# A change to a kernel

A Trainium2 kernel in raw Bass. Each change is traced through the code before it is run; then its result is given, and at the end why.

## The kernel

This version passes the check below.

~~~python
from contextlib import ExitStack
import concourse.bass as bass
from concourse import mybir
from concourse.alu_op_type import AluOpType as ALU
F32 = mybir.dt.float32
F32R = mybir.dt.float32r
I32 = mybir.dt.int32
ACT = mybir.ActivationFunctionType
P = 128
TILES = 4
HALVES = 2
ROWS = 8
RING = 8
COVER = {"cols": 1.0, "zt": 1.0, "h1": 0.25, "h2": 0.25, "y": 0.25}
COVER_STAGE = 2.5
LEAD = 7
SLOTS = 32
QUAD = 4
BANK = 512
HOT = 5
def build(nc, dense_t, ids, hot_ids, tables, hot_tables, w1, b1, w2, b2, w3, out):
    nf = len(tables)
    nh = len(hot_tables)
    feats = nf + nh + 1
    batch = dense_t.shape[1]
    n_super = TILES * P
    n_half = n_super // HALVES
    tiles_half = TILES // HALVES
    supers = batch // n_super
    groups = P // QUAD
    assert n_super // QUAD == P and batch % n_super == 0 and 2 * n_half == BANK
    pairs = feats * (feats - 1) // 2
    kz = 117
    n_kz = pairs // kz
    assert kz * n_kz == pairs
    d1, d2 = w1.shape[1], w2.shape[1]
    m1, m2 = d1 // P, d2 // P
    hot_rows = hot_tables[0].shape[0]
    kh = hot_rows // ROWS
    assert kh <= P and all(t.shape[0] == hot_rows for t in hot_tables)
    turn_groups = [list(range(f, min(f + 4, nf))) for f in range(0, nf, 4)]
    n_turn = len(turn_groups)
    fills_half = nh + tiles_half * n_turn
    per_fill = BANK // (QUAD * feats)
    n_gram = groups // per_fill
    assert n_gram * per_fill == groups
    gram_half = tiles_half * n_gram
    groups_half = tiles_half * groups
    pair_start = [q * feats - q * (q + 1) // 2 for q in range(feats)]
    col_groups = [list(range(q, min(q + 4, feats - 1))) for q in range(0, feats - 1, 4)]
    n_cols = len(col_groups)
    tail = ([("cols", g) for g in range(n_cols)] + [("zt", k) for k in range(n_kz)]
            + [("h1", m) for m in range(m1)] + [("h2", m) for m in range(m2)] + [("y", 0)])
    tail_count = {kind: len([1 for key in tail if key[0] == kind]) for kind in ("cols", "zt", "h1", "h2", "y")}
    tail_bank = {key: j % 2 for j, key in enumerate(tail)}
    tail_nth = {key: j // 2 for j, key in enumerate(tail)}
    tail_per = [len([j for j in range(len(tail)) if j % 2 == b]) for b in range(2)]
    parts = {"cols": 1, "zt": 1, "h1": n_kz + 1, "h2": m1, "y": 1}
    tail_steps = [("tail", key, part) for key in tail for part in range(parts[key[0]])]
    items = HALVES * nh
    chunks = items * ROWS
    assert items % 2 == 0 and nh >= 5
    def chunk_steps(at):
        step = [("chunk", at)]
        if (at + LEAD - 1) % (2 * ROWS) == 0:
            step.append(("ids", (at + LEAD) // (2 * ROWS)))
        return step
    early = 2 * ROWS
    first_steps = [("ids", 0)] + [step for at in range(early) for step in chunk_steps(at)]
    def plan(first, last):
        steps = []
        for half in range(HALVES):
            tail_half = [] if first and half == 0 else [(*step, half) for step in tail_steps]
            turns = [[("turn", half * tiles_half + k, g) for g in range(n_turn)] for k in range(tiles_half)]
            n = nh * ROWS - early
            tail_at = [0.0]
            for _, key, part, *_ in tail_half:
                ends = part == parts[key[0]] - 1 and key[1] == tail_count[key[0]] - 1
                tail_at.append(tail_at[-1] + (COVER_STAGE if ends else COVER[key[0]]))
            scale = 1.1 * n / tail_at[-1] if tail_half else 0
            turn_at = [(i * (n // ROWS) // n_turn + 1) * ROWS - 1 for i in range(n_turn)]
            for i in range(n):
                steps += [step for step, at in zip(tail_half, tail_at) if i - 1 < at * scale <= i]
                steps += chunk_steps(half * nh * ROWS + early + i)
                steps += [turn for turn, at in zip(turns[0], turn_at) if at == i]
            steps += [step for step, at in zip(tail_half, tail_at) if at * scale > n - 1]
            assert len([s for s in steps if s[0] == "tail" and s[3] == half]) == len(tail_half)
            m = half * gram_half
            for i in range(n_gram):
                steps += turns[1][i * n_turn // n_gram:(i + 1) * n_turn // n_gram]
                steps.append(("gram", m + i))
            m += n_gram
            at = (half + 1) * nh * ROWS
            for i in range(n_gram):
                steps.append(("gram", m + i))
                if half == 0 or not last:
                    for c in range(i * early // n_gram, (i + 1) * early // n_gram):
                        steps += chunk_steps(at + c)
            steps.append(("xt free",))
        return [step for step in steps if not last or step != ("ids", items // 2)]
    fill_steps = [("hot", s[1] // ROWS) if s[0] == "chunk" else s for s in first_steps + plan(True, True)
                  if s[0] == "turn" or (s[0] == "chunk" and s[1] % ROWS == 0)]
    fill_no = {step: n for n, step in enumerate(fill_steps)}
    fills = len(fill_steps)
    assert fills == HALVES * fills_half
    with ExitStack() as ctx:
        def sb(name, shape, dt=F32):
            return ctx.enter_context(nc.sbuf_tensor(name, shape, dt))
        def psum(name, shape):
            return ctx.enter_context(nc.psum_tensor(name, shape, F32))
        def sem(name):
            return ctx.enter_context(nc.semaphore(name))
        ident = sb("ident", [P, P])
        ids_sb = [sb(f"ids_sb{k}", [P, nf], I32) for k in range(TILES)]
        raw = [sb(f"raw{k}", [P, nf, P]) for k in range(TILES)]
        xt = sb("xt", [P, n_half, SLOTS])
        dense_sb = sb("dense_sb", [P, batch])
        hot_hi = sb("hot_hi", [P, nh, ROWS, P], F32R)
        hot_lo = sb("hot_lo", [P, nh, ROWS, P], F32R)
        ids_row = sb("ids_row", [nh, batch], F32R)
        pick = sb("pick", [nh, nh, P], F32R)
        row_no = sb("row_no", [P, ROWS])
        onehot = sb("onehot", [P, RING, n_half], F32R)
        gram = sb("gram", [P, groups_half, feats])
        z = sb("z", [P, QUAD, pairs])
        zt_hi = sb("zt_hi", [P, n_kz, n_half], F32R)
        zt_lo = sb("zt_lo", [P, n_kz, n_half], F32R)
        h1 = sb("h1", [P, m1, n_half])
        h1_hi = sb("h1_hi", [P, m1, n_half], F32R)
        h1_lo = sb("h1_lo", [P, m1, n_half], F32R)
        h2 = sb("h2", [P, m2, n_half])
        w1z_hi = sb("w1z_hi", [P, n_kz, d1], F32R)
        w1z_lo = sb("w1z_lo", [P, n_kz, d1], F32R)
        w1d_sb = sb("w1d_sb", [P, d1])
        w2_hi = sb("w2_hi", [P, m1, d2], F32R)
        w2_lo = sb("w2_lo", [P, m1, d2], F32R)
        w3_sb = sb("w3_sb", [P, m2])
        b1_sb = sb("b1_sb", [P, m1])
        b2_sb = sb("b2_sb", [P, m2])
        hot_in = [buf[0:kh, n * ROWS:(n + 1) * ROWS, :].rearrange("p a b -> p (a b)")
                  for buf, count in ((raw[3], 2), (raw[2], 2), (raw[1], 2)) for n in range(count)]
        assert len(hot_in) >= nh
        ids_row_in = xt[0:nh, :, :].rearrange("j b f -> j (b f)")[:, 0:batch].bitcast(I32)
        w1z_in = gram[:, :, :].rearrange("p g q -> p (g q)")[0:kz, 0:n_kz * d1]
        w2_in = z[:, :, :].rearrange("p s c -> p (s c)")[:, 0:m1 * d2]
        pick_in = z[0:nh, :, :].rearrange("j s c -> j (s c)")[:, 0:nh * P]
        x_ps = [psum(f"x_ps{b}", [P, BANK]) for b in range(3)]
        ids_ps = psum("ids_ps", [P, 2, n_half])
        gram_ps = [psum(f"gram_ps{b}", [P, BANK]) for b in range(2)]
        tail_ps = [psum(f"tail_ps{b}", [P, BANK]) for b in range(2)]
        slots_opened = sem("slots_opened")
        slot_ids_opened = sem("slot_ids_opened")
        ids_opened = sem("ids_opened")
        stages_opened = sem("stages_opened")
        ids_in = [sem(f"ids_in{k}") for k in range(TILES)]
        rows_in = [[sem(f"rows_in{k}_{g}") for g in range(n_turn)] for k in range(TILES)]
        hot_landed = [sem(f"hot_landed{j}") for j in range(nh)]
        ids_row_landed = sem("ids_row_landed")
        dense_in = sem("dense_in")
        weights_in = sem("weights_in")
        weights_rounded = sem("weights_rounded")
        weights_split = sem("weights_split")
        zt_rounded = sem("zt_rounded")
        h1_rounded = sem("h1_rounded")
        h1_split = sem("h1_split")
        ident_ready = sem("ident_ready")
        consts_ready = sem("consts_ready")
        hot_rounded = sem("hot_rounded")
        hot_split = sem("hot_split")
        ids_row_ready = sem("ids_row_ready")
        xt_cleared = sem("xt_cleared")
        ids_full = sem("ids_full")
        chunk_ready = sem("chunk_ready")
        chunk_used = sem("chunk_used")
        turn_full = [sem(f"turn_full{k}") for k in range(TILES)]
        x_copied = sem("x_copied")
        dense_copied = sem("dense_copied")
        gram_full = sem("gram_full")
        gram_act = sem("gram_act")
        gram_dve = sem("gram_dve")
        tail_full = {kind: sem(f"{kind}_full") for kind in tail_count}
        tail_copied = [sem(f"tail_copied{b}") for b in range(2)]
        y_stored = sem("y_stored")
        block = ctx.enter_context(nc.Block())
        def reach(eng, which, value):
            if not isinstance(value, int) or value > 0:
                eng.wait_ge(which, value)
        def gram_copy(eng, copy, done, quads, T, m):
            eng.wait_ge(gram_full, T * (HALVES * gram_half) + (m + 1))
            if m % gram_half == 0:
                reach(eng, tail_full["cols"], T * (HALVES * n_cols) + m // gram_half * n_cols)
            for s in quads:
                rows = slice(32 * s, 32 * s + 32)
                src = gram_ps[m % 2][rows, 0:per_fill * QUAD * feats].rearrange(
                    "p (g c) -> p g c", g=per_fill)[:, :, s * feats:(s + 1) * feats]
                last = copy(gram[rows, per_fill * (m % gram_half):per_fill * (m % gram_half + 1), :], src)
            last.then_inc(done, 1)
        def counted(T, half, per_half, more):
            return T * (HALVES * per_half) + ((half - 1) * per_half + more)
        def tail_copy(eng, copy, T, half, key):
            kind, j = key
            bank = tail_bank[key]
            ps = tail_ps[bank]
            eng.wait_ge(tail_full[kind], counted(T, half, tail_count[kind], j + 1))
            if kind == "cols":
                for c, q in enumerate(col_groups[j]):
                    src = ps[0:groups_half, c * P:(c + 1) * P].rearrange("g (s p) -> g s p", s=QUAD)[:, :, q + 1:feats]
                    last = copy(z[0:groups_half, :, pair_start[q]:pair_start[q] + feats - 1 - q], src)
            elif kind == "zt":
                src = ps[0:kz, 0:n_half].rearrange("p (s g) -> p g s", s=QUAD)
                nc.scalar.copy(zt_hi[0:kz, j, :].rearrange("p (g s) -> p g s", s=QUAD), src).then_inc(zt_rounded, 1)
                return
            elif kind == "h1":
                first = nc.scalar.activation(h1[:, j, :], ps[:, 0:n_half], ACT.Relu, bias=b1_sb[:, j:j + 1])
                first.then_inc(tail_copied[bank], 1)
                eng.wait_ge(tail_copied[bank], counted(T, half, tail_per[bank], tail_nth[key] + 1))
                nc.scalar.copy(h1_hi[:, j, :], h1[:, j, :]).then_inc(h1_rounded, 1)
                return
            elif kind == "h2":
                last = nc.scalar.activation(h2[:, j, :], ps[:, 0:n_half], ACT.Relu, bias=b2_sb[:, j:j + 1])
            else:
                last = nc.scalar.copy(dense_sb[0:1, bass.ds(counted(T, half, n_half, 0), n_half)], ps[0:1, 0:n_half])
            last.then_inc(tail_copied[bank], 1)
        def last_by_vector(key):
            return key[0] == "cols" and tail_bank[key] == 1
        def tail_split(dve, T, half, key):
            kind, j = key
            bank = tail_bank[key]
            if kind == "zt":
                dve.wait_ge(zt_rounded, counted(T, half, n_kz, j + 1))
                src = tail_ps[bank][0:kz, 0:n_half].rearrange("p (s g) -> p g s", s=QUAD)
                hi, lo = (part[0:kz, j, :].rearrange("p (g s) -> p g s", s=QUAD) for part in (zt_hi, zt_lo))
                nc.vector.tensor_tensor(lo, src, hi.bitcast(F32), ALU.subtract).then_inc(tail_copied[bank], 1)
            elif kind == "h1":
                dve.wait_ge(h1_rounded, counted(T, half, m1, j + 1))
                nc.vector.tensor_tensor(h1_lo[:, j, :], h1[:, j, :], h1_hi[:, j, :].bitcast(F32),
                                        ALU.subtract).then_inc(h1_split, 1)
        @block.sync
        def _(sp):
            for k in range(TILES):
                sp.dma_start(ids_sb[k][:, :], ids[:, k, :]).then_inc(ids_in[k], 16)
            sp.dma_start(ids_row_in, hot_ids).then_inc(ids_row_landed, 16)
            for j in range(nh):
                sp.dma_start(hot_in[j], hot_tables[j].rearrange("(p c) d -> p (c d)", c=ROWS)).then_inc(
                    hot_landed[j], 16)
            sp.dma_start(dense_sb[:, :], dense_t).then_inc(dense_in, 16)
            sp.dma_start(w1z_in.rearrange("p (k n) -> p k n", k=n_kz),
                         w1[0:pairs, :].rearrange("(k p) n -> p k n", p=kz)).then_inc(weights_in, 16)
            sp.dma_start(w1d_sb[:, :], w1[pairs:pairs + P, :]).then_inc(weights_in, 16)
            sp.dma_start(w3_sb[:, :], w3).then_inc(weights_in, 16)
            sp.dma_start(b1_sb[:, :], b1).then_inc(weights_in, 16)
            sp.dma_start(b2_sb[:, :], b2).then_inc(weights_in, 16)
            sp.wait_ge(ids_row_ready, 2)
            sp.dma_start(w2_in.rearrange("p (k n) -> p k n", k=m1),
                         w2.rearrange("(k p) n -> p k n", p=P)).then_inc(weights_in, 16)
            with sp.Fori(1, supers) as T:
                for k in range(TILES):
                    sp.wait_ge(turn_full[k], T * n_turn)
                    sp.sem_inc(slot_ids_opened, 1)
                    sp.dma_start(ids_sb[k][:, :], ids[:, bass.ds(T * TILES + k, 1), :].rearrange(
                        "p o f -> p (o f)")).then_inc(ids_in[k], 16)
        @block.gpsimd
        def _(pool):
            nc.gpsimd.memset(ident[:, :], 0.0).then_inc(consts_ready, 1)
            nc.gpsimd.memset(pick_in, 0.0).then_inc(consts_ready, 1)
            pool.wait_ge(consts_ready, 2)
            nc.gpsimd.affine_select(out=ident[:, :], in_=ident[:, :], compare_op=ALU.not_equal, fill=1.0, base=0,
                                    pattern=[[-1, P]], channel_multiplier=1).then_inc(ident_ready, 1)
            pick3 = pick_in.rearrange("j (k p) -> j k p", k=nh)
            nc.gpsimd.affine_select(out=pick3, in_=pick3, compare_op=ALU.not_equal, fill=1.0, base=0,
                                    pattern=[[-1, nh], [0, P]], channel_multiplier=1).then_inc(consts_ready, 1)
            nc.gpsimd.iota(row_no[:, :], pattern=[[1, ROWS]], base=0, channel_multiplier=ROWS,
                           allow_small_or_imprecise_dtypes=True).then_inc(consts_ready, 1)
            def gathers(T):
                for k in range(TILES):
                    pool.wait_ge(ids_in[k], (T + 1) * 16)
                    reach(pool, turn_full[k], T * n_turn)
                    if isinstance(T, int) and k > 0:
                        pool.wait_ge(hot_split, nh)
                    pool.sem_inc(slots_opened, 1)
                    for g, fs in enumerate(turn_groups):
                        for f in fs:
                            nc.gpsimd.indirect_dma_start(
                                out=raw[k][:, f, :], out_offset=None, in_=tables[f],
                                in_offset=bass.IndirectOffsetOnAxis(ap=ids_sb[k][:, f:f + 1], axis=0),
                            ).then_inc(rows_in[k][g], 16)
            gathers(0)
            with pool.Fori(1, supers) as T:
                gathers(T)
        @block.tensor
        def _(pe):
            def x_free(T, n):
                reach(pe, x_copied, T * fills + (n - (len(x_ps) - 1) if n > 0 else 0))
                return x_ps[n % len(x_ps)]
            def turn_rows(T, k, g):
                pe.wait_ge(rows_in[k][g], (T + 1) * (16 * len(turn_groups[g])))
                ps = x_free(T, fill_no["turn", k, g])
                for c, f in enumerate(turn_groups[g]):
                    last = nc.tensor.transpose(ps[:, c * P:(c + 1) * P], raw[k][:, f, :], ident[:, :])
                last.then_inc(turn_full[k], 1)
            def hot_ids_spread(T, pair):
                reach(pe, chunk_ready, T * chunks + pair * 2 * ROWS)
                pe.sem_inc(ids_opened, 1)
                for i in range(2):
                    half, j = divmod(2 * pair + i, nh)
                    last = nc.tensor.matmul(ids_ps[:, i, :], pick[:, j, :],
                                            ids_row[:, bass.ds(T * n_super + half * n_half, n_half)],
                                            start=True, stop=True)
                last.then_inc(ids_full, 1)
            def hot_chunk(T, at):
                item, c = divmod(at, ROWS)
                half, j = divmod(item, nh)
                n = fill_no["hot", item]
                ps = (x_free(T, n) if c == 0 else x_ps[n % len(x_ps)])[:, 0:n_half]
                if isinstance(T, int) and T == 0 and half == 0 and c == 0:
                    pe.wait_ge(hot_split, j + 1)
                pe.wait_ge(chunk_ready, T * chunks + (at + 1))
                for table in (hot_hi, hot_lo):
                    last = nc.tensor.matmul(ps, table[0:kh, j, c, :], onehot[0:kh, at % RING, :],
                                            start=(c == 0 and table is hot_hi), stop=(c == ROWS - 1 and table is hot_lo))
                last.then_inc(chunk_used, 1)
            def products(T, m):
                for done in (gram_act, gram_dve):
                    reach(pe, done, T * (HALVES * gram_half) + (m - 1))
                for g in range(per_fill):
                    b = ((m % gram_half) * per_fill + g) * QUAD
                    col = g * QUAD * feats
                    last = nc.tensor.matmul(gram_ps[m % 2][:, col:col + QUAD * feats],
                                            xt[:, b:b + QUAD, :].rearrange("p b f -> p (b f)"),
                                            xt[:, b:b + QUAD, 0:feats], start=True, stop=True)
                last.then_inc(gram_full, 1)
            def tail_has(kind, T, half):
                for b in range(2):
                    nth = [tail_nth[key] for key in tail if key[0] == kind and tail_bank[key] == b]
                    if nth:
                        pe.wait_ge(tail_copied[b], counted(T, half, tail_per[b], max(nth) + 1))
            def tail_step(T, key, part, half):
                kind, j = key
                bank = tail_bank[key]
                ps = tail_ps[bank]
                if part == 0:
                    if j == 0:
                        if kind == "cols":
                            for done in (gram_act, gram_dve):
                                pe.wait_ge(done, counted(T, half, gram_half, gram_half))
                        elif kind == "h2":
                            pe.wait_ge(h1_split, counted(T, half, m1, m1))
                        else:
                            tail_has({"zt": "cols", "h1": "zt", "y": "h2"}[kind], T, half)
                    reach(pe, tail_copied[bank], counted(T, half, tail_per[bank], tail_nth[key]))
                    if kind in ("cols", "zt"):
                        pe.sem_inc(stages_opened, 1)
                if kind == "cols":
                    for c, q in enumerate(col_groups[j]):
                        last = nc.tensor.transpose(ps[0:groups_half, c * P:(c + 1) * P], gram[:, :, q], ident[:, :])
                elif kind == "zt":
                    for s in range(QUAD):
                        last = nc.tensor.transpose(ps[0:kz, s * groups_half:(s + 1) * groups_half],
                                                   z[0:groups_half, s, j * kz:(j + 1) * kz],
                                                   ident[0:groups_half, 0:groups_half])
                elif kind == "h1":
                    w = slice(j * P, (j + 1) * P)
                    if part == 0:
                        last = nc.tensor.matmul(ps[:, 0:n_half], w1d_sb[:, w],
                                                dense_sb[:, bass.ds(counted(T, half, n_half, 0), n_half)],
                                                start=True, stop=False)
                    else:
                        k = part - 1
                        for n, (a, b) in enumerate(((w1z_hi, zt_hi), (w1z_hi, zt_lo), (w1z_lo, zt_hi))):
                            last = nc.tensor.matmul(ps[:, 0:n_half], a[0:kz, k, w], b[0:kz, k, :],
                                                    start=False, stop=(part == n_kz and n == 2))
                elif kind == "h2":
                    for n, (a, b) in enumerate(((w2_hi, h1_hi), (w2_hi, h1_lo), (w2_lo, h1_hi))):
                        last = nc.tensor.matmul(ps[:, 0:n_half], a[:, part, j * P:(j + 1) * P], b[:, part, :],
                                                start=(part == 0 and n == 0), stop=(part == m1 - 1 and n == 2))
                else:
                    for c in range(m2):
                        last = nc.tensor.matmul(ps[0:1, 0:n_half], w3_sb[:, c:c + 1], h2[:, c, :],
                                                start=(c == 0), stop=(c == m2 - 1))
                if part == parts[kind] - 1:
                    last.then_inc(tail_full[kind], 1)
            def walk(T, steps):
                for kind, *what in steps:
                    if kind == "ids":
                        hot_ids_spread(T + what[0] // (items // 2), what[0] % (items // 2))
                    elif kind == "chunk":
                        hot_chunk(T + what[0] // chunks, what[0] % chunks)
                    elif kind == "turn":
                        turn_rows(T, *what)
                    elif kind == "tail":
                        tail_step(T, *what)
                    elif kind == "gram":
                        half, first = divmod(what[0], gram_half)
                        if first % n_gram == 0:
                            k = half * tiles_half + first // n_gram
                            pe.wait_ge(x_copied, T * fills + (fill_no["turn", k, n_turn - 1] + 1))
                            pe.wait_ge(dense_copied, T * HALVES + (half + 1))
                        products(T, *what)
            pe.wait_ge(ident_ready, 1)
            pe.wait_ge(ids_row_ready, 2)
            walk(0, first_steps)
            pe.wait_ge(weights_in, 6 * 16)
            pe.wait_ge(weights_split, 2)
            pe.wait_ge(dense_in, 16)
            walk(0, plan(True, False))
            with pe.Fori(1, supers - 1) as T:
                walk(T, plan(False, False))
            walk(supers - 1, plan(False, True))
            for _, key, part in tail_steps:
                tail_step(supers, key, part, 0)
        @block.scalar
        def _(act):
            copy = nc.scalar.copy
            def hot_copy(T, at):
                T, at = T + at // chunks, at % chunks
                half, j = divmod(at // ROWS, nh)
                act.wait_ge(chunk_used, T * chunks + (at + 1))
                copy(xt[:, :, nf + j], x_ps[fill_no["hot", at // ROWS] % len(x_ps)][:, 0:n_half]).then_inc(x_copied, 1)
                if j == 0:
                    copy(xt[:, :, nf + nh], dense_sb[:, bass.ds(T * n_super + half * n_half, n_half)]
                         ).then_inc(dense_copied, 1)
            def walk(T, steps):
                waiting, grams = [], 0
                for kind, *what in steps:
                    if kind == "chunk":
                        at = what[0]
                        if at % ROWS == ROWS - 1:
                            if at // ROWS % nh < early // ROWS and at >= early:
                                waiting.append(at)
                            else:
                                hot_copy(T, at)
                    elif kind == "xt free":
                        for m, at in enumerate(waiting):
                            if m == 0:
                                act.wait_ge(gram_full, T * (HALVES * gram_half) + grams)
                            hot_copy(T, at)
                        waiting = []
                    elif kind == "turn":
                        k, g = what
                        fs = turn_groups[g]
                        act.wait_ge(turn_full[k], T * n_turn + (g + 1))
                        n = fill_no["turn", k, g]
                        b = (k % tiles_half) * P
                        src = x_ps[n % len(x_ps)][:, 0:len(fs) * P].rearrange("p (f b) -> p b f", b=P)
                        copy(xt[:, b:b + P, fs[0]:fs[-1] + 1], src).then_inc(x_copied, 1)
                    elif kind == "tail":
                        key, part, half = what
                        if part == parts[key[0]] - 1:
                            tail_copy(act, copy, T, half, key)
                    elif kind == "gram":
                        gram_copy(act, copy, gram_act, (0, 1), T, *what)
                        grams = what[0] + 1
            for j in range(nh):
                act.wait_ge(hot_landed[j], 16)
                copy(hot_hi[0:kh, j, :, :].rearrange("p c d -> p (c d)"), hot_in[j]).then_inc(hot_rounded, 1)
            act.wait_ge(xt_cleared, 1)
            act.wait_ge(dense_in, 16)
            walk(0, first_steps)
            act.wait_ge(weights_in, 6 * 16)
            for hi, rows, src in ((w1z_hi, kz, w1z_in), (w2_hi, P, w2_in)):
                copy(hi[0:rows, :, :].rearrange("p k n -> p (k n)"), src).then_inc(weights_rounded, 1)
            act.wait_ge(weights_split, 2)
            walk(0, plan(True, False))
            with act.Fori(1, supers - 1) as T:
                walk(T, plan(False, False))
            walk(supers - 1, plan(False, True))
            for key in tail:
                if not last_by_vector(key):
                    tail_copy(act, copy, supers, 0, key)
            act.wait_ge(tail_copied[0], supers * HALVES * tail_per[0])
            act.dma_start(out, dense_sb[0:1, :]).then_inc(y_stored, 16)
            act.wait_ge(y_stored, 16)
        @block.vector
        def _(dve):
            copy = nc.vector.tensor_copy
            def make_chunk(T, at):
                item, c = divmod(at, ROWS)
                if at % (2 * ROWS) == 0:
                    dve.wait_ge(ids_full, T * (items // 2) + (item // 2 + 1))
                reach(dve, chunk_used, T * chunks + (at + 1 - RING))
                nc.vector.tensor_scalar(onehot[0:kh, at % RING, :], ids_ps[0:kh, item % 2, :],
                                        row_no[0:kh, c:c + 1], None, ALU.is_equal).then_inc(chunk_ready, 1)
            def walk(T, steps):
                for kind, *what in steps:
                    if kind == "chunk":
                        at = what[0] + LEAD
                        if at < chunks or not (isinstance(T, int) and T == supers - 1):
                            make_chunk(T + at // chunks, at % chunks)
                    elif kind == "tail":
                        key, part, half = what
                        if part == parts[key[0]] - 1:
                            tail_split(dve, T, half, key)
                    elif kind == "gram":
                        gram_copy(dve, copy, gram_dve, (2, 3), T, *what)
            dve.wait_ge(ids_row_landed, 16)
            copy(ids_row[:, :], ids_row_in).then_inc(ids_row_ready, 1)
            dve.wait_ge(ids_row_ready, 1)
            nc.vector.memset(xt[:, :, feats:], 0.0).then_inc(xt_cleared, 1)
            dve.wait_ge(consts_ready, 4)
            copy(pick[:, :, :].rearrange("j k p -> j (k p)"), pick_in).then_inc(ids_row_ready, 1)
            for j in range(nh):
                dve.wait_ge(hot_rounded, j + 1)
                nc.vector.tensor_tensor(hot_lo[0:kh, j, :, :].rearrange("p c d -> p (c d)"), hot_in[j],
                                        hot_hi[0:kh, j, :, :].rearrange("p c d -> p (c d)").bitcast(F32),
                                        ALU.subtract).then_inc(hot_split, 1)
            for at in range(LEAD):
                make_chunk(0, at)
            walk(0, first_steps)
            for n, (hi, lo, rows, src) in enumerate(((w1z_hi, w1z_lo, kz, w1z_in), (w2_hi, w2_lo, P, w2_in))):
                dve.wait_ge(weights_rounded, n + 1)
                hi, lo = (part[0:rows, :, :].rearrange("p k n -> p (k n)") for part in (hi, lo))
                nc.vector.tensor_tensor(lo, src, hi.bitcast(F32), ALU.subtract).then_inc(weights_split, 1)
            walk(0, plan(True, False))
            with dve.Fori(1, supers - 1) as T:
                walk(T, plan(False, False))
            walk(supers - 1, plan(False, True))
            for key in tail:
                if last_by_vector(key):
                    tail_copy(dve, copy, supers, 0, key)
                else:
                    tail_split(dve, supers, 0, key)
def kernel(**inputs):
    import numpy as np
    import concourse.bacc as bacc
    from concourse.bass_utils import run_bass_kernel_spmd
    batch, n_tables = inputs["ids"].shape
    rows = [inputs[f"tbl_{f}"].shape[0] for f in range(n_tables)]
    hot = sorted(range(n_tables), key=lambda f: rows[f])[:HOT]
    cold = [f for f in range(n_tables) if f not in hot]
    order = cold + hot + [n_tables]
    start = [i * (n_tables + 1) - i * (i + 1) // 2 for i in range(n_tables + 1)]
    pair_rows = [start[min(a, b)] + abs(a - b) - 1 for n, a in enumerate(order) for b in order[n + 1:]]
    w1 = np.asarray(inputs["W_top1"])
    ids = np.asarray(inputs["ids"])
    arrays = {
        "dense_t": inputs["r_dense_x"].T,
        "ids": ids[:, cold].reshape(batch // P, P, len(cold)).transpose(1, 0, 2),
        "hot_ids": ids[:, hot].T,
        "w1": np.concatenate([w1[pair_rows], w1[len(pair_rows):]]),
        "b1": np.asarray(inputs["b_top1"]).reshape(-1, P).T,
        "w2": inputs["W_top2"],
        "b2": np.asarray(inputs["b_top2"]).reshape(-1, P).T,
        "w3": np.asarray(inputs["W_top3"]).reshape(-1, P).T,
    }
    for f in range(n_tables):
        arrays[f"tbl_{f}"] = inputs[f"tbl_{f}"]
    arrays = {n: np.ascontiguousarray(a) for n, a in arrays.items()}
    nc = bacc.Bacc("TRN2", target_bir_lowering=False, num_devices=1)
    ap = {n: nc.dram_tensor(f"in_{n}", a.shape, mybir.dt.from_np(a.dtype), kind="ExternalInput").ap()
          for n, a in arrays.items()}
    y = nc.dram_tensor("y_out", (1, batch), F32, kind="ExternalOutput").ap()
    build(nc, ap["dense_t"], ap["ids"], ap["hot_ids"], [ap[f"tbl_{f}"] for f in cold], [ap[f"tbl_{f}"] for f in hot],
          ap["w1"], ap["b1"], ap["w2"], ap["b2"], ap["w3"], y)
    r = run_bass_kernel_spmd(nc, [{f"in_{n}": a for n, a in arrays.items()}], core_ids=[0])
    return r.results[0]["y_out"].reshape(batch, 1)
~~~

## The check

Each version is built for the chip and then run in the instruction-level simulator with its race detector on. The run must end, and the outputs must be finite and agree with the reference within bounds. A version can fail by a data race, a semaphore race, a deadlock, NaN or inf, wrong values, a read of memory that it has not written, or a refusal by the build. The simulator fills memory that was never written with NaN and refuses most reads of bytes that still belong to an earlier tile.

## Change 1, to the kernel above

~~~diff
--- before.py
+++ after.py
@@ -11,13 +11,14 @@
 HALVES = 2
 ROWS = 8
 RING = 8
-COVER = {"cols": 1.0, "zt": 1.0, "h1": 0.25, "h2": 0.25, "y": 0.25}
+COVER = {"cols": 1.0, "zt": 1.0, "h1": 0.2, "h2": 0.15, "y": 0.25}
 COVER_STAGE = 2.5
 LEAD = 7
+SLACK = 1
 SLOTS = 32
 QUAD = 4
 BANK = 512
-HOT = 5
+HOT = 6
 def build(nc, dense_t, ids, hot_ids, tables, hot_tables, w1, b1, w2, b2, w3, out):
     nf = len(tables)
     nh = len(hot_tables)
@@ -55,16 +56,21 @@
     tail_bank = {key: j % 2 for j, key in enumerate(tail)}
     tail_nth = {key: j // 2 for j, key in enumerate(tail)}
     tail_per = [len([j for j in range(len(tail)) if j % 2 == b]) for b in range(2)]
-    parts = {"cols": 1, "zt": 1, "h1": n_kz + 1, "h2": m1, "y": 1}
+    layer = {kind: [("hi", "hi", k) for k in range(n)] + [("lo", "hi", k) for k in range(n)]
+             + [("hi", "lo", k) for k in range(n)] for kind, n in (("h1", n_kz), ("h2", m1))}
+    layer["h1"].insert(0, ("w", "x", 0))
+    parts = {"cols": 1, "zt": 1, "h1": -(-len(layer["h1"]) // 2), "h2": -(-len(layer["h2"]) // 2), "y": 1}
     tail_steps = [("tail", key, part) for key in tail for part in range(parts[key[0]])]
     items = HALVES * nh
     chunks = items * ROWS
     assert items % 2 == 0 and nh >= 5
     def chunk_steps(at):
         step = [("chunk", at)]
-        if (at + LEAD - 1) % (2 * ROWS) == 0:
-            step.append(("ids", (at + LEAD) // (2 * ROWS)))
+        if (at + LEAD - SLACK) % (2 * ROWS) == 0:
+            step.append(("ids", (at + LEAD - SLACK) // (2 * ROWS)))
         return step
+    def made_at(at):
+        return [c for c in range(at, at + LEAD + 1) if at == max(c, c // (2 * ROWS) * (2 * ROWS) + SLACK) - LEAD]
     early = 2 * ROWS
     first_steps = [("ids", 0)] + [step for at in range(early) for step in chunk_steps(at)]
     def plan(first, last):
@@ -123,6 +129,7 @@
         onehot = sb("onehot", [P, RING, n_half], F32R)
         gram = sb("gram", [P, groups_half, feats])
         z = sb("z", [P, QUAD, pairs])
+        zt = sb("zt", [P, n_kz, n_half])
         zt_hi = sb("zt_hi", [P, n_kz, n_half], F32R)
         zt_lo = sb("zt_lo", [P, n_kz, n_half], F32R)
         h1 = sb("h1", [P, m1, n_half])
@@ -138,7 +145,7 @@
         b1_sb = sb("b1_sb", [P, m1])
         b2_sb = sb("b2_sb", [P, m2])
         hot_in = [buf[0:kh, n * ROWS:(n + 1) * ROWS, :].rearrange("p a b -> p (a b)")
-                  for buf, count in ((raw[3], 2), (raw[2], 2), (raw[1], 2)) for n in range(count)]
+                  for buf, count in ((raw[1], 2), (raw[2], 2), (raw[3], 2)) for n in range(count)]
         assert len(hot_in) >= nh
         ids_row_in = xt[0:nh, :, :].rearrange("j b f -> j (b f)")[:, 0:batch].bitcast(I32)
         w1z_in = gram[:, :, :].rearrange("p g q -> p (g q)")[0:kz, 0:n_kz * d1]
@@ -161,6 +168,7 @@
         weights_rounded = sem("weights_rounded")
         weights_split = sem("weights_split")
         zt_rounded = sem("zt_rounded")
+        zt_split = sem("zt_split")
         h1_rounded = sem("h1_rounded")
         h1_split = sem("h1_split")
         ident_ready = sem("ident_ready")
@@ -208,39 +216,39 @@
                     last = copy(z[0:groups_half, :, pair_start[q]:pair_start[q] + feats - 1 - q], src)
             elif kind == "zt":
                 src = ps[0:kz, 0:n_half].rearrange("p (s g) -> p g s", s=QUAD)
-                nc.scalar.copy(zt_hi[0:kz, j, :].rearrange("p (g s) -> p g s", s=QUAD), src).then_inc(zt_rounded, 1)
-                return
+                first = nc.scalar.copy(zt[0:kz, j, :].rearrange("p (g s) -> p g s", s=QUAD), src)
             elif kind == "h1":
                 first = nc.scalar.activation(h1[:, j, :], ps[:, 0:n_half], ACT.Relu, bias=b1_sb[:, j:j + 1])
-                first.then_inc(tail_copied[bank], 1)
-                eng.wait_ge(tail_copied[bank], counted(T, half, tail_per[bank], tail_nth[key] + 1))
-                nc.scalar.copy(h1_hi[:, j, :], h1[:, j, :]).then_inc(h1_rounded, 1)
-                return
             elif kind == "h2":
                 last = nc.scalar.activation(h2[:, j, :], ps[:, 0:n_half], ACT.Relu, bias=b2_sb[:, j:j + 1])
             else:
                 last = nc.scalar.copy(dense_sb[0:1, bass.ds(counted(T, half, n_half, 0), n_half)], ps[0:1, 0:n_half])
-            last.then_inc(tail_copied[bank], 1)
+            if kind in ("zt", "h1"):
+                rows, whole, hi, rounded = (kz, zt, zt_hi, zt_rounded) if kind == "zt" else (P, h1, h1_hi, h1_rounded)
+                first.then_inc(tail_copied[bank], 1)
+                eng.wait_ge(tail_copied[bank], counted(T, half, tail_per[bank], tail_nth[key] + 1))
+                nc.scalar.copy(hi[0:rows, j, :], whole[0:rows, j, :]).then_inc(rounded, 1)
+            else:
+                last.then_inc(tail_copied[bank], 1)
         def last_by_vector(key):
             return key[0] == "cols" and tail_bank[key] == 1
         def tail_split(dve, T, half, key):
             kind, j = key
-            bank = tail_bank[key]
             if kind == "zt":
                 dve.wait_ge(zt_rounded, counted(T, half, n_kz, j + 1))
-                src = tail_ps[bank][0:kz, 0:n_half].rearrange("p (s g) -> p g s", s=QUAD)
-                hi, lo = (part[0:kz, j, :].rearrange("p (g s) -> p g s", s=QUAD) for part in (zt_hi, zt_lo))
-                nc.vector.tensor_tensor(lo, src, hi.bitcast(F32), ALU.subtract).then_inc(tail_copied[bank], 1)
+                nc.vector.tensor_tensor(zt_lo[0:kz, j, :], zt[0:kz, j, :], zt_hi[0:kz, j, :].bitcast(F32),
+                                        ALU.subtract).then_inc(zt_split, 1)
             elif kind == "h1":
                 dve.wait_ge(h1_rounded, counted(T, half, m1, j + 1))
                 nc.vector.tensor_tensor(h1_lo[:, j, :], h1[:, j, :], h1_hi[:, j, :].bitcast(F32),
                                         ALU.subtract).then_inc(h1_split, 1)
         @block.sync
         def _(sp):
-            for k in range(TILES):
-                sp.dma_start(ids_sb[k][:, :], ids[:, k, :]).then_inc(ids_in[k], 16)
+            sp.dma_start(ids_sb[0][:, :], ids[:, 0, :]).then_inc(ids_in[0], 16)
             sp.dma_start(ids_row_in, hot_ids).then_inc(ids_row_landed, 16)
             for j in range(nh):
+                if 0 < j < TILES:
+                    sp.dma_start(ids_sb[j][:, :], ids[:, j, :]).then_inc(ids_in[j], 16)
                 sp.dma_start(hot_in[j], hot_tables[j].rearrange("(p c) d -> p (c d)", c=ROWS)).then_inc(
                     hot_landed[j], 16)
             sp.dma_start(dense_sb[:, :], dense_t).then_inc(dense_in, 16)
@@ -276,7 +284,7 @@
                     pool.wait_ge(ids_in[k], (T + 1) * 16)
                     reach(pool, turn_full[k], T * n_turn)
                     if isinstance(T, int) and k > 0:
-                        pool.wait_ge(hot_split, nh)
+                        pool.wait_ge(hot_split, min(2 * k, nh))
                     pool.sem_inc(slots_opened, 1)
                     for g, fs in enumerate(turn_groups):
                         for f in fs:
@@ -343,10 +351,12 @@
                         if kind == "cols":
                             for done in (gram_act, gram_dve):
                                 pe.wait_ge(done, counted(T, half, gram_half, gram_half))
+                        elif kind == "h1":
+                            pe.wait_ge(zt_rounded, counted(T, half, n_kz, n_kz))
                         elif kind == "h2":
-                            pe.wait_ge(h1_split, counted(T, half, m1, m1))
+                            pe.wait_ge(h1_rounded, counted(T, half, m1, m1))
                         else:
-                            tail_has({"zt": "cols", "h1": "zt", "y": "h2"}[kind], T, half)
+                            tail_has({"zt": "cols", "y": "h2"}[kind], T, half)
                     reach(pe, tail_copied[bank], counted(T, half, tail_per[bank], tail_nth[key]))
                     if kind in ("cols", "zt"):
                         pe.sem_inc(stages_opened, 1)
@@ -358,21 +368,26 @@
                         last = nc.tensor.transpose(ps[0:kz, s * groups_half:(s + 1) * groups_half],
                                                    z[0:groups_half, s, j * kz:(j + 1) * kz],
                                                    ident[0:groups_half, 0:groups_half])
-                elif kind == "h1":
+                elif kind in layer:
+                    products_of = layer[kind]
                     w = slice(j * P, (j + 1) * P)
-                    if part == 0:
-                        last = nc.tensor.matmul(ps[:, 0:n_half], w1d_sb[:, w],
-                                                dense_sb[:, bass.ds(counted(T, half, n_half, 0), n_half)],
-                                                start=True, stop=False)
-                    else:
-                        k = part - 1
-                        for n, (a, b) in enumerate(((w1z_hi, zt_hi), (w1z_hi, zt_lo), (w1z_lo, zt_hi))):
-                            last = nc.tensor.matmul(ps[:, 0:n_half], a[0:kz, k, w], b[0:kz, k, :],
-                                                    start=False, stop=(part == n_kz and n == 2))
-                elif kind == "h2":
-                    for n, (a, b) in enumerate(((w2_hi, h1_hi), (w2_hi, h1_lo), (w2_lo, h1_hi))):
-                        last = nc.tensor.matmul(ps[:, 0:n_half], a[:, part, j * P:(j + 1) * P], b[:, part, :],
-                                                start=(part == 0 and n == 0), stop=(part == m1 - 1 and n == 2))
+                    for n in range(2 * part, min(2 * part + 2, len(products_of))):
+                        a, b, k = products_of[n]
+                        if b == "lo" and k == 0 and j == 0:
+                            if kind == "h1":
+                                pe.wait_ge(zt_split, counted(T, half, n_kz, n_kz))
+                            else:
+                                pe.wait_ge(h1_split, counted(T, half, m1, m1))
+                        if b == "x":
+                            weights, moving = w1d_sb[:, w], dense_sb[:, bass.ds(counted(T, half, n_half, 0), n_half)]
+                        elif kind == "h1":
+                            weights = {"hi": w1z_hi, "lo": w1z_lo}[a][0:kz, k, w]
+                            moving = {"hi": zt_hi, "lo": zt_lo}[b][0:kz, k, :]
+                        else:
+                            weights = {"hi": w2_hi, "lo": w2_lo}[a][:, k, w]
+                            moving = {"hi": h1_hi, "lo": h1_lo}[b][:, k, :]
+                        last = nc.tensor.matmul(ps[:, 0:n_half], weights, moving,
+                                                start=(n == 0), stop=(n == len(products_of) - 1))
                 else:
                     for c in range(m2):
                         last = nc.tensor.matmul(ps[0:1, 0:n_half], w3_sb[:, c:c + 1], h2[:, c, :],
@@ -388,6 +403,9 @@
                     elif kind == "turn":
                         turn_rows(T, *what)
                     elif kind == "tail":
+                        if isinstance(T, int) and T == 0 and what == [tail[0], 0, 1]:
+                            pe.wait_ge(weights_in, 6 * 16)
+                            pe.wait_ge(weights_split, 2)
                         tail_step(T, *what)
                     elif kind == "gram":
                         half, first = divmod(what[0], gram_half)
@@ -399,8 +417,6 @@
             pe.wait_ge(ident_ready, 1)
             pe.wait_ge(ids_row_ready, 2)
             walk(0, first_steps)
-            pe.wait_ge(weights_in, 6 * 16)
-            pe.wait_ge(weights_split, 2)
             pe.wait_ge(dense_in, 16)
             walk(0, plan(True, False))
             with pe.Fori(1, supers - 1) as T:
@@ -448,6 +464,11 @@
                         if part == parts[key[0]] - 1:
                             tail_copy(act, copy, T, half, key)
                     elif kind == "gram":
+                        if isinstance(T, int) and T == 0 and what[0] == 0:
+                            act.wait_ge(weights_in, 6 * 16)
+                            for hi, rows, src in ((w1z_hi, kz, w1z_in), (w2_hi, P, w2_in)):
+                                copy(hi[0:rows, :, :].rearrange("p k n -> p (k n)"), src).then_inc(weights_rounded, 1)
+                            act.wait_ge(weights_split, 2)
                         gram_copy(act, copy, gram_act, (0, 1), T, *what)
                         grams = what[0] + 1
             for j in range(nh):
@@ -456,10 +477,6 @@
             act.wait_ge(xt_cleared, 1)
             act.wait_ge(dense_in, 16)
             walk(0, first_steps)
-            act.wait_ge(weights_in, 6 * 16)
-            for hi, rows, src in ((w1z_hi, kz, w1z_in), (w2_hi, P, w2_in)):
-                copy(hi[0:rows, :, :].rearrange("p k n -> p (k n)"), src).then_inc(weights_rounded, 1)
-            act.wait_ge(weights_split, 2)
             walk(0, plan(True, False))
             with act.Fori(1, supers - 1) as T:
                 walk(T, plan(False, False))
@@ -475,6 +492,11 @@
             copy = nc.vector.tensor_copy
             def make_chunk(T, at):
                 item, c = divmod(at, ROWS)
+                if isinstance(T, int) and T == 0 and item < nh and c == 0:
+                    dve.wait_ge(hot_rounded, item + 1)
+                    nc.vector.tensor_tensor(hot_lo[0:kh, item, :, :].rearrange("p c d -> p (c d)"), hot_in[item],
+                                            hot_hi[0:kh, item, :, :].rearrange("p c d -> p (c d)").bitcast(F32),
+                                            ALU.subtract).then_inc(hot_split, 1)
                 if at % (2 * ROWS) == 0:
                     dve.wait_ge(ids_full, T * (items // 2) + (item // 2 + 1))
                 reach(dve, chunk_used, T * chunks + (at + 1 - RING))
@@ -483,33 +505,29 @@
             def walk(T, steps):
                 for kind, *what in steps:
                     if kind == "chunk":
-                        at = what[0] + LEAD
-                        if at < chunks or not (isinstance(T, int) and T == supers - 1):
-                            make_chunk(T + at // chunks, at % chunks)
+                        for at in made_at(what[0]):
+                            if at < chunks or not (isinstance(T, int) and T == supers - 1):
+                                make_chunk(T + at // chunks, at % chunks)
                     elif kind == "tail":
                         key, part, half = what
                         if part == parts[key[0]] - 1:
                             tail_split(dve, T, half, key)
                     elif kind == "gram":
+                        if isinstance(T, int) and T == 0 and what[0] == 0:
+                            for n, (hi, lo, rows, src) in enumerate(((w1z_hi, w1z_lo, kz, w1z_in), (w2_hi, w2_lo, P, w2_in))):
+                                dve.wait_ge(weights_rounded, n + 1)
+                                hi, lo = (part[0:rows, :, :].rearrange("p k n -> p (k n)") for part in (hi, lo))
+                                nc.vector.tensor_tensor(lo, src, hi.bitcast(F32), ALU.subtract).then_inc(weights_split, 1)
                         gram_copy(dve, copy, gram_dve, (2, 3), T, *what)
             dve.wait_ge(ids_row_landed, 16)
             copy(ids_row[:, :], ids_row_in).then_inc(ids_row_ready, 1)
             dve.wait_ge(ids_row_ready, 1)
-            nc.vector.memset(xt[:, :, feats:], 0.0).then_inc(xt_cleared, 1)
             dve.wait_ge(consts_ready, 4)
             copy(pick[:, :, :].rearrange("j k p -> j (k p)"), pick_in).then_inc(ids_row_ready, 1)
-            for j in range(nh):
-                dve.wait_ge(hot_rounded, j + 1)
-                nc.vector.tensor_tensor(hot_lo[0:kh, j, :, :].rearrange("p c d -> p (c d)"), hot_in[j],
-                                        hot_hi[0:kh, j, :, :].rearrange("p c d -> p (c d)").bitcast(F32),
-                                        ALU.subtract).then_inc(hot_split, 1)
             for at in range(LEAD):
                 make_chunk(0, at)
+            nc.vector.memset(xt[:, :, feats:], 0.0).then_inc(xt_cleared, 1)
             walk(0, first_steps)
-            for n, (hi, lo, rows, src) in enumerate(((w1z_hi, w1z_lo, kz, w1z_in), (w2_hi, w2_lo, P, w2_in))):
-                dve.wait_ge(weights_rounded, n + 1)
-                hi, lo = (part[0:rows, :, :].rearrange("p k n -> p (k n)") for part in (hi, lo))
-                nc.vector.tensor_tensor(lo, src, hi.bitcast(F32), ALU.subtract).then_inc(weights_split, 1)
             walk(0, plan(True, False))
             with dve.Fori(1, supers - 1) as T:
                 walk(T, plan(False, False))
~~~

### Trace

1. Hunks in order.
   - `COVER`: new pacing of tail steps. `SLACK = 1`. `HOT` 5→6, so `nh`, `nf`, `n_turn` and `fills` change.
   - `layer`: h1/h2 products are split two to a part.
   - `chunk_steps`/`made_at`: schedule of `onehot` production.
   - New `zt` buffer and `zt_split` semaphore. `hot_in` order becomes raw[1], raw[2], raw[3].
   - `tail_copy`/`tail_split`: zt goes PSUM→`zt`→`zt_hi`, and `zt_lo` is made from `zt`. `tail_copied` for zt is now raised by scalar.
   - Sync: ids loads interleaved with the hot tables. Pool: wait `hot_split, min(2 * k, nh)`.
   - PE: waits `zt_rounded`, `h1_rounded`, then the splits later; the weights wait moves to the first tail step.
   - Scalar and vector: weight splitting moves to gram 0; `hot_lo` splitting moves into `make_chunk`; the `xt` memset moves after the first seven chunks.

2. Shapes. `kz * n_kz == pairs` with kz = 117 fits feats = 27 (351 = 3·117), taken here. Then nf = 20, nh = 6, n_turn = 5, items = 12, chunks = 96, fills = 12 + 20 = 32 = 2·(6 + 2·5). n_gram = 8, gram_half = 16, groups_half = 64. `hot_in` needs 16 of 20 rows in each raw, giving six slices. `all(t.shape[0] == hot_rows ...)` must hold for the six smallest tables; table sizes are not printed, so nothing is concluded.

3. Space in bytes, with d1 = 512, d2 = 256 (m1 = 4, m2 = 2), the sizes suggested by `w1z_in` and `w2_in`: ident 512, ids_sb 320, raw 40960, xt 32768, hot_hi+hot_lo 49152, pick 3072, row_no 32, onehot 8192, gram 6912, z 5616, zt 3072, zt_hi+zt_lo 6144, h1 4096, its parts 8192, h2 2048, w1z 12288, w1d 2048, w2 8192, small 32: 193648. `dense_sb` and `ids_row` add 8·batch; batch 2048 gives 210032 against about 212,800. That leaves about 2,800 bytes. Batch is not printed, so this is conditional, though growth is only about 9.7 KB. PSUM stays 3+1+2+2 = 8 banks. Semaphores fall: `rows_in` loses four, two are added.

4. Does `made_at` skip or repeat a chunk? For c not a multiple of 16 the step is c−7; for c = 16 it is 17−7 = 10. Step 9 makes none, step 10 makes 16 and 17, step 11 makes 18. Step 0 makes 7, after `range(LEAD)` made 0–6. The last wrap: step 88 makes 95, step 90 makes 96 and 97, which become T+1 or are skipped in the final super. Every chunk is made once.

5. Can that schedule deadlock? At step 10 PE runs chunk 10, then ids pair 1, waiting `chunk_ready` 16. Chunk 15 was made at step 8 and needs `chunk_used` 8. Then chunk 16 needs `ids_full` 2 and `chunk_used` 9; 17 needs 10. All come from steps up to 10. At step 90 the pair is (90+6)//16 = 6, removed only in the last plan. No cycle appears.

6. Three x banks with 32 fills: does the super boundary reuse a full one? Fill 31 sits in bank 1, and next fill 0 in bank 0 waits `T * fills`, every earlier copy. Fill 1 follows on PE in order, and fill 2 waits the same count. Tile 0's turns fall at i = 7, 7, 15, 23, 31, each at an item's end. Tile 0's last turn comes after item 5's fill, so the gram wait on `x_copied` covers every hot copy. Scalar's deferred items 6, 7, 12, 13 are copied at `xt free` in fill order.

7. Hot tables. Gather into raw[1] waits `hot_split` 2, raw[2] 4, raw[3] 6, matching slices 0–1, 2–3, 4–5. Each split follows `hot_rounded, item + 1`, so both reads of a slice end first. The split of item 5 falls at step 33 of half 0, before PE wants any tile 1 rows, and tile 0 has no such wait. PE's `hot_split, j + 1` precedes the first `hot_lo` read.

8. `xt` memset later: the hot ids live there. `dve.wait_ge(ids_row_ready, 1)` still precedes it. Scalar raises `hot_rounded` before waiting `xt_cleared`, while vector's chunks 0–6 touch only item 0 and need no `chunk_used`. The memset is therefore reached, and scalar's xt writes follow it.

9. zt path. Scalar writes `zt`, raises `tail_copied`, waits for nth+1, then writes `zt_hi`. Is `tail_copied` mixed between engines? Only the final bank 1 cols come from vector, and PE's `tail_has("cols")` waits for them before any zt transpose. PE part 0 of h1 waits `zt_rounded` for all three. `zt_lo` enters at n = 7 (part 3), after `zt_split`. The next half's rewrite of `zt` follows PE's later steps, which follow both vector's and scalar's reads. Operands are legal: `zt` is F32 on 117 partitions and `zt_lo` is written as F32R like `h1_lo`.

10. h1 has 10 products in 5 parts: start at n = 0, stop at n = 9. h2 has 12 in 6, with `h1_lo` from n = 8 after `h1_split`. Every hi·hi, lo·hi and hi·lo is present once. The bank wait at part 0 is kept, and h2's first reads need `h1_hi`, ordered by `h1_rounded`.

11. Weights. PE's condition `what == [tail[0], 0, 1]` matches the first tail step of T = 0, in half 1, so w1d, w3 and both splits are ready before use. Scalar waits `weights_in` 96 and the splits before its gram copy; biases are used later still. Vector reaches gram 0 on chunks whose needs lie earlier in scalar's walk, so scalar's wait for `weights_split` 2 ends.

12. Does vector overwrite `w1z_in` while it is read? Scalar's reads end before `weights_rounded` 2, which vector waits for. Vector's own subtract reads gram rows 0–116, then the w2 subtract runs, then `gram_copy` writes rows 64–127. The removed order once ran through PE's `weights_split` wait and `chunk_used`; only vector's queue orders these now. The Trainium skill calls VectorE strict FIFO and says the next op does not start until the pipe empties; its warning concerns read-after-write, while this is write-after-read with an op between. Whether the detector demands a semaphore here is not shown, so this remains the residual risk.

13. Weighing: no value fault or cycle was found. The riskiest new access is vector's gram write over `w1z_in`, closed by the `weights_rounded` wait for scalar and by the in-order vector queue for itself. The unseen table sizes and the tight SBUF total come next. The forecast is that the version should pass.

Verdict before the run: it passes the check (chance of passing: 73 in 100).

### Result

The version failed with a data race.

~~~text
RaceCondition: Single-core race (core 0)
WRITE(gram) without proper synchronization with prior op READ(gram) which is DVE instruction #65, but this WRITE is only synchronized with DVE instructions through #57.
Prior Instruction I-5084 : DVE TensorTensor wait:S[weights_rounded]>=1 out=[dt.float32r@w1z_lo_set:[[1536, 117], [1, 1536]]] in=[dt.float32@gram_set:[[1728, 117], [1, 1536]], dt.float32@w1z_hi_set:[[1536, 117], [1, 1536]]] op=AluOpType.subtract  update:S[weights_split]++1
Current Instruction I-5088 : DVE TensorCopy wait:S[gram_full]>=1 out=[dt.float32@gram_set+110592:[[1728, 32], [1, 108]]] in=[dt.float32@gram_ps0_set+32822:[[512, 32], [108, 4], [1, 27]]] 
~~~

## Trying a fix

Step 12 names this pair as the residual risk. DVE instruction #65, I-5084, reads `gram` on 117 partitions; I-5088 writes 32 rows from offset 110592 = 64·1728, partition 64, knowing DVE only through #57. Queue order is insufficient; the writer must wait for `weights_split`.

~~~diff
--- before.py
+++ after.py
@@ -519,4 +519,5 @@
                                 hi, lo = (part[0:rows, :, :].rearrange("p k n -> p (k n)") for part in (hi, lo))
                                 nc.vector.tensor_tensor(lo, src, hi.bitcast(F32), ALU.subtract).then_inc(weights_split, 1)
+                            dve.wait_ge(weights_split, 2)
                         gram_copy(dve, copy, gram_dve, (2, 3), T, *what)
             dve.wait_ge(ids_row_landed, 16)
~~~

Both increments come from the vector subtracts queued just before the new wait, so it completes and orders every read of `w1z_in` and `w2_in` before the first gram copy. Scalar and PE already wait for the same count, so no cycle arises and no space is added. The remaining risk is a second fault later in the walk, in the `zt` path or the onehot schedule; none was found in the code. Chance of passing: 87 in 100.

The patched version passed the check.

The run confirms that `dve.wait_ge(weights_split, 2)` ends the reported race, and the check finds no second fault; the patched version was not run on a chip. The patch cures the fault for the check by giving vector's `gram` write a completion to wait on. It keeps the whole change and gives up only the chance for vector's first gram copy to be issued before both subtracts have completed.

## Why change 1 failed

The deciding rule comes from the message: queue order on the vector engine does not count as synchronisation in the check, even for a write after a read.

In the older kernel PE ran `pe.wait_ge(weights_split, 2)` before `walk(0, plan(True, False))`, so `gram_full` implied that both subtracts had ended. The change moved that wait to the first tail step, after gram 0.

The Trainium skill calls VectorE strict FIFO, and its measured stale cases are reads after writes.

On a chip. Only the checker objects to this; by the code and the pages no harm to the result on a chip follows (not run).

The trace in hindsight. Step 12 reached the pair, named it and left it open as the residual risk. Step 13 is the false step: it called the write closed by "the in-order vector queue for itself", which assumes that the detector accepts queue order on one engine, and so turned the open point into a pass.

The printed code gave a warning: `copy(ids_row[:, :], ids_row_in)` reads bytes in `xt`, and `dve.wait_ge(ids_row_ready, 1)` stands before vector's own `memset` of `xt`. That is the same read-then-write on one engine, with a wait placed for it, and step 8 even cited that wait.

Step 12 named PE's `weights_split` wait and `chunk_used` as the lost order; that held, but it left out that the same early wait also reached vector through `gram_full`. The message's strides, 3·512 and 64·27, confirm d1 = 512 from step 3 and the 64 and 27 of step 2. The patched version passed with nothing else altered.

To carry over. When a wait moves later on one engine, list every semaphore that carried its order onward, here `chunk_used`, `ids_full` and `gram_full` among others, and check buffer reuse, including a vector write after vector's own read, for a semaphore path or an explicit drain rather than queue order.
